# A change to a kernel

A Trainium2 kernel in raw Bass. Each change is traced through the code before it is run; then its result is given, and at the end why.

## The inputs

From the reference program:

~~~python
kernel_name = 'mk_xattn_ffn_d2_seqx_r8_87b434'
~~~

The reference program's inputs, by name, type and shape:

~~~text
x: float32 [32, 64, 512]
ctx_4096: float32 [32, 64, 512]
L0_xattn_Wq: float32 [512, 4096]
L0_xattn_bq: float32 [4096]
L0_xattn_Wkv: float32 [512, 2048]
L0_xattn_bkv: float32 [2048]
L0_xattn_Wo: float32 [4096, 512]
L0_xattn_bo: float32 [512]
L0_ffn_gate_w: float32 [512, 8]
L0_ffn_up_w: float32 [512, 1024]
L0_ffn_down_w: float32 [1024, 512]
L0_ffn_fc1_w: float32 [512, 256]
L0_ffn_fc2_w: float32 [256, 512]
L0_ffn_expert_w: float32 [256, 256]
L0_ffn_ln_gamma: float32 [512]
L0_ffn_ln_beta: float32 [512]
L1_xattn_wq: float32 [512, 512]
L1_xattn_wk: float32 [128, 512]
L1_xattn_wv: float32 [128, 512]
L1_xattn_wo: float32 [512, 512]
L1_xattn_ln_w: float32 [512]
L1_ffn_W_gate: float32 [512, 8]
L1_ffn_b_gate: float32 [8]
L1_ffn_W_e: float32 [8, 512, 512]
L1_ffn_b_e: float32 [8, 512]
~~~

## The kernel

This version passes the check below. Parts that the changes do not touch are left out, as marked.

~~~python
from collections import namedtuple
from contextlib import ExitStack
import concourse.bass as bass
from concourse import mybir
F32 = mybir.dt.float32
F16 = mybir.dt.float16
U32 = mybir.dt.uint32
ACT = mybir.ActivationFunctionType
ALU = mybir.AluOpType
AX = mybir.AxisListType
ds = bass.ds
P = 128
D = 512
KC = D // P
NTOK = 32 * 64
NT = NTOK // P
NC = 4
CH = NTOK // NC
TC = CH // P
BC = CH // 64
NG = 8
HG = 4
# ... lines 23 to 25 left out
NE = 8
# ... lines 27 to 37 left out
def w(eng, sem, value):
    if not (isinstance(value, int) and value <= 0):
        eng.wait_ge(sem, value)
# ... lines 41 to 43 left out
def build(nc, x, ctxT, wB, wX, biasB, bo, gam, bet, lnw, be, bg, w_split, out):
    with ExitStack() as stack:
        def sb(name, cols, dt=F16):
            return stack.enter_context(nc.sbuf_tensor(name, [P, cols], dt))[:, :]
        def sem(name):
            return stack.enter_context(nc.semaphore(name))
# ... lines 50 to 52 left out
        CT = sb("CT", NC * 2 * KC * CH).rearrange("p (c s k n) -> p c s k n", c=NC, s=2, k=KC)
# ... lines 54 to 57 left out
        R4 = sb("R4", 13312)
        R5 = sb("R5", 1024, F32)
        yn = sb("yn", D, F32)
# ... lines 61 to 77 left out
        def parts(region, off, k, n):
            return region[:, off:off + 2 * k * n].rearrange("p (s k n) -> p s k n", s=2, k=k)
        raw = R3.rearrange("p (s n) -> p s n", s=2)
        beb = R3.rearrange("p (e n) -> p e n", e=NE)
        xs = R4[:, 0:2048].rearrange("p (i s d) -> p i s d", i=2, s=2)
# ... lines 83 to 87 left out
        qT = R4[:, 2048:6144].rearrange("p (s b h l) -> p s b h l", s=2, b=BC, h=HG)
# ... lines 89 to 92 left out
        V = R4[:, 7168:9216].rearrange("p (b s d) -> p b s d", b=BC, s=2)
# ... lines 94 to 101 left out
        Wdn, Wex, Wfc2 = parts(R2, 10240, INT // P, D), parts(R2, 18432, LAT // P, LAT), parts(R2, 19456, LAT // P, D)
        Wg0, Wg1 = parts(g0w, 0, KC, NE), parts(g1w, 0, KC, NE)
        T1 = parts(R4, 2048, KC, CH)
        xlT, eoT = parts(R4, 6144, 2, CH), parts(R4, 8192, 2, CH)
        rel = R4[:, 10240:12288].bitcast(F32).rearrange("p (i n) -> p i n", i=2)
        h32 = R4[:, 12288:13312].bitcast(F32)
        hT = parts(R1, 8192, INT // P, CH)
        gamb, betb = R5[:, 0:D], R5[:, D:2 * D]
        bob = R5[:, 0:D]
# ... lines 111 to 116 stand in the diff
            return cols.rearrange("p (g j s d) -> p g j s d", g=NG, j=2, s=4)
        def qturned(cols):
            return cols.rearrange("p (b t l) -> p b t l", b=2, t=16)
        def kturned(cols):
            return cols.rearrange("p (g n) -> p g n", g=NG)
        def vhalves(cols):
            return cols.rearrange("p (b s n) -> p b s n", b=2, s=2)
# ... lines 124 to 131 left out
        tmp = R2[:, 18432:20480].bitcast(F32).rearrange("p (i n) -> p i n", i=2)
        acc = R2[:, 20480:21504].bitcast(F32)
        REST = Place(qs=heads(R4[:, 4096:6144]), PT=R4[:, 4096:6144], ks=kheads(R4[:, 6144:7168]), qT=qturned(R4[:, 7168:9216]),
                     kT=kturned(R4[:, 9216:10240]), V=vhalves(R4[:, 10240:10752]), E=exps(R4[:, 10752:12800].bitcast(F32)),
# ... lines 136 to 141 stand in the diff
        yn2 = R3[:, 1536:2048]
        y_last = R2[:, 15360:16384].bitcast(F32)
        T20 = parts(R1, 0, KC, P)
        TILE0 = Place(qs=heads(R1[:, 1024:3072]), PT=R1[:, 1024:3072], ks=kheads(R1[:, 3072:4096]), qT=qturned(R1[:, 4096:6144]),
                      kT=kturned(R1[:, 6144:7168]), V=vhalves(R1[:, 7168:7680]), E=exps(R3[:, 0:1024]),
                      PP=phalves(R3[:, 1024:2048].bitcast(F16)), on=R1[:, 7680:8192].bitcast(F32),
                      onh=ohalves(R3[:, 2048:2560]), oT=oturned(R3[:, 0:512]), yn=R1[:, 7168:8192].bitcast(F32),
                      b_q=2, b_kv=3, b_tq=(0, 1), b_tk=4, b_s=(2, 3), b_tp=((6, 7), (6, 7)), b_pv=4, b_to=5, b_y=4)
        def early(n):
            return isinstance(n, int) and n < 2
        def s_banks(n, b):
            return home(n).b_s if early(n) or b == 0 else (4, 5)
        def s_parts(n, b):
            if early(n):
# ... lines 156 to 164 stand in the diff
        be_in = {e: sem(f"be_in{e}") for e in range(0, NE, 2)}
        w_scaled, w_hi, w_lo = sem("w_scaled"), sem("w_hi"), sem("w_lo")
        w0_hi, w0_lo = sem("w0_hi"), sem("w0_lo")
        kv0_in, q0_in, o0_in, ctx0_in, bias_in = (sem(n) for n in ("kv0_in", "q0_in", "o0_in", "ctx0_in", "bias_in"))
        ctx_hi, ctx_lo = sem("ctx_hi"), sem("ctx_lo")
        id_zero, id_ready, bias_ready, bo_added = sem("id_zero"), sem("id_ready"), sem("bias_ready"), sem("bo_added")
        n_bn, n_mv, n_arg, n_ln, n_r0, n_a, n_a2, n_b, n_r = (sem("n_" + s) for s in "bn mv arg ln r0 a a2 b r".split())
        n_xn, n_hi, n_lo, n_turned, n_stored = (sem("n_" + s) for s in "xn hi lo turned stored".split())
        p_mm, p_hi, p_lo = sem("p_mm"), sem("p_hi"), sem("p_lo")
        s_mm, s_max, s_sub, s_exp, s_sum, s_rec, s_prob, s_phi, s_plo = (
            sem("s_" + s) for s in "mm max sub exp sum rec prob phi plo".split())
        t_in = [sem("t_in0"), sem("t_in1")]
        o_mm, o_hi, o_lo = sem("o_mm"), sem("o_hi"), sem("o_lo")
        y_mm, y_add = sem("y_mm"), sem("y_add")
        u_mm, u_rel, u_sq, u_hi, u_lo = (sem("u_" + s) for s in "mm rel sq hi lo".split())
        g_mm, g_top, g_sum = sem("g_mm"), sem("g_top"), sem("g_sum")
# ... lines 181 to 186 stand in the diff
            sem("b_" + s) for s in "s max sub exp sum rec phi plo".split())
        b_t, b_tev, b_o, b_on, b_ohi, b_olo = (sem("b_" + s) for s in "t tev o on ohi olo".split())
        a_to, a_toev, a_y, a_add = (sem("a_" + s) for s in "to toev y add".split())
        r_mm, r_lg, r_top, r_idx, r_f, r_m1, r_m2, r_mask = (sem("r_" + s) for s in "mm lg top idx f m1 m2 mask".split())
        e_mm, e_bias, e_rel, e_acc, x_done = (sem(s) for s in "e_mm e_bias e_rel e_acc x_done".split())
        z_ready = sem("z_ready")
        st_out = sem("st_out")
        z0_ready = sem("z0_ready")
        up_in, fc1_in, ex_in, dn_in, fc2_in = (sem(n) for n in ("up_in", "fc1_in", "ex_in", "dn_in", "fc2_in"))
        wq_in, wkv_in, wo_in, g1_in = sem("wq_in"), sem("wkv_in"), sem("wo_in"), sem("g1_in")
        we_in = [sem(f"we_in{e}") for e in range(NE)]
        waits_passed = sem("waits_passed")
        def alone(eng, sem_, value):
            eng.wait_ge(sem_, value)
# ... lines 201 to 204 left out
        def attn_stat(n):
            return n * 2 + 30 if not isinstance(n, int) or n > 1 else (28, 33)[n]
        def ffn_stat(n):
            return n * 2 + 35 if not isinstance(n, int) or n < NT - 2 else 48 + n
        def attn_turn(n):
            return n * 2 + 31 if not isinstance(n, int) or n > 0 else 28
# ... lines 211 to 216 left out
        def ffn_turn(n):
            return n * 2 + 34 if not isinstance(n, int) or n < NT - 1 else 63
# ... lines 219 to 223 left out
        def _(sp):
# ... lines 225 to 244 left out
            sp.dma_start(bgb, bg.broadcast_to([P, NE])).then_inc(const_in, 16)
# ... lines 246 to 259 left out
            def store(x, conv):
                sp.wait_ge(w_lo, conv + 1)
                dst = w_split[ds(x, 1)].rearrange("a p n -> (a p) n") if not isinstance(x, int) else w_split[x]
                sp.dma_start(dst, staged).then_inc(st_out, 16)
# ... lines 264 to 285 left out
            def ready(piece_, start, n, region, off, total, sem_, at=0):
                x = PIECES.index(piece_)
                src = w_split[x].rearrange("p (s n) -> p s n", s=2)[:, :, start:start + n]
                dst = region[:, off:off + 2 * total].rearrange("p (s n) -> p s n", s=2)[:, :, at:at + n]
                sp.dma_start(dst, src).then_inc(sem_, 16)
            def expert(e):
                ready(8 + e, 0, 2048, R1 if e < 4 else R2, 4096 * (e % 4), 2048, we_in[e])
# ... lines 293 to 306 left out
            sp.wait_ge(n_lo, NT + TC)
# ... lines 308 to 314 left out
            sp.wait_ge(a_kv, 2)
# ... lines 316 to 318 left out
            sp.wait_ge(n_lo, ffn_stat(0) + 1)
# ... lines 320 to 330 left out
            def blocks(cols):
                return cols.rearrange("p (k n) -> p k n", n=P)
            def turn_q(n):
# ... lines 334 to 340 stand in the diff
            def turn_p(n, b):
# ... lines 342 to 359 stand in the diff
        @block.gpsimd
        def _(pool):
            g = nc.gpsimd
# ... lines 363 to 366 left out
            g.iota(iota8, pattern=[[1, NE]], base=0, channel_multiplier=0,
# ... lines 368 to 399 left out
            g.memset(V[64:P, :, 1, :], 0.0).then_inc(z_ready, 1)
            pool.wait_ge(z_ready, 1)
# ... lines 402 to 431 left out
            pool.wait_ge(n_lo, NT)
            spare_piece(EX0, EX0 % 2, EX0 // 2 - 1, None, row_scale=lnwT)
            with pool.Fori(0, 3) as i:
                for par in range(2):
                    pool.wait_ge(y_mm, i * 32 + 16 * (par + 1))
# ... lines 437 to 447 left out
            g.memset(TILE0.ks[:, :, :, 3, :], 0.0).then_inc(z0_ready, 1)
            g.memset(TILE0.qs[:, :, 3, :], 0.0).then_inc(z0_ready, 1)
            pool.wait_ge(n_lo, attn_stat(0) + 1)
            pool.wait_ge(z0_ready, 2)
            g.memset(TILE0.V[64:P, :, 1, :], 0.0).then_inc(z0_ready, 1)
            pool.wait_ge(u_mm, 12 * NC)
            pool.wait_ge(g_mm, NC)
            pool.wait_ge(u_sq, 8 * NC)
            g.memset(REST.ks[:, :, :, 3, :], 0.0).then_inc(z_ready, 1)
# ... lines 457 to 462 stand in the diff
                    if e > 1:
                        pool.wait_ge(e_acc, n * (NE - 1) + e - 1)
                    g.tensor_tensor(acc, acc, tmp[:, e % 2, :], ALU.add).then_inc(e_acc, 1)
                pool.wait_ge(e_acc, n * (NE - 1) + NE - 1)
                xt = X[:, ds(n, 1), :].rearrange("p a d -> p (a d)")
                g.tensor_tensor(xt, xt, acc, ALU.add).then_inc(x_done, 1)
            add_experts(0)
            with pool.Fori(1, NT) as n:
# ... lines 471 to 505 left out
        def chunk_xn(dve, n, t, xt, buf):
            if t >= 2:
                dve.wait_ge(n_lo, n - 1)
            nc.vector.tensor_scalar(buf[:, t % 2, :], xt, cmv[:, t, 0:1], croot[:, 5 * TC + t:5 * TC + t + 1],
                                    ALU.subtract, ALU.mult).then_inc(n_xn, 1)
        def tile_lo(dve, n, par, src, turned=None):
            dve.wait_ge(n_hi, n + 1)
            w(dve, n_turned, n - 1 if turned is None else turned)
            nc.vector.tensor_tensor(xs[:, par, 1, :], src, xs[:, par, 0, :], ALU.subtract).then_inc(n_lo, 1)
        def tile_hi(act, n, par, src, turned=None):
            act.wait_ge(n_xn, n + 1)
            w(act, n_turned, n - 1 if turned is None else turned)
            nc.scalar.activation(xs[:, par, 0, :], src, ACT.Copy).then_inc(n_hi, 1)
        def tile_turn(pe, n, par, bank, stored):
            pe.wait_ge(n_lo, n + 1)
            w(pe, n_stored, stored)
            for sk in range(2 * KC):
                last = pe.transpose(banks16[bank][:, sk * P:(sk + 1) * P],
                                    xs[:, par, sk // KC, (sk % KC) * P:(sk % KC + 1) * P], ident)
            last.then_inc(n_turned, 1)
        def tile_store(act, n, bank, dst):
            act.wait_ge(n_turned, n + 1)
            nc.scalar.activation(dst, banks16[bank][:, 0:2 * KC * P].rearrange("p (a n) -> p a n", a=2 * KC),
                                 ACT.Copy).then_inc(n_stored, 1)
        def norm_stats(dve, n, par, xt, rms=False):
# ... lines 531 to 537 left out
        def norm_root(act, n, par):
            root(act, stat[:, 16 * par + 8:16 * par + 14], 1, tile_root(n), n_arg, n_ln, n_r0)
        def norm_apply(dve, n, par, xt, buf):
            s = stat[:, 16 * par:16 * par + 16]
            newton(dve, s[:, 8:14], 1, tile_root(n), n_r0, n_a, n_a2, n_b, n_r)
            nc.vector.tensor_scalar(buf, xt, s[:, 6:7], s[:, 13:14], ALU.subtract, ALU.mult).then_inc(n_xn, 1)
        def n_is_first(n):
            return isinstance(n, int) and n == 0
        def has(n, back):
            return not isinstance(n, int) or 0 <= n - back < NT
# ... lines 548 to 550 left out
        def _(pe):
# ... lines 552 to 633 left out
            def b_step(s, c, par, last, norm=None, split=None):
# ... lines 635 to 637 left out
                pe.wait_ge(p_lo, 6 if isinstance(s, int) and s == 0 else s * 6 + 5)
                b_scores(s, 0)
                b_scores(s, 1)
                early = isinstance(s, int) and s < 2
# ... lines 642 to 644 left out
                if last:
# ... lines 646 to 659 left out
                    pe.wait_ge(n_stored, norm + TC)
# ... lines 661 to 679 left out
                if early:
# ... lines 681 to 685 left out
                    pe.wait_ge(n_stored, norm + TC)
            pe.wait_ge(w0_lo, 1)
            pe.wait_ge(ctx_lo, 1)
            pe.wait_ge(z_ready, 1)
            for place, j in enumerate(FIRST):
                if place == 2:
                    for t in range(TC):
                        tile_turn(pe, t, t % 2, 2 + t % 2, t - 1)
                    pe.wait_ge(n_stored, TC)
# ... lines 695 to 701 left out
            pe.wait_ge(n_stored, 2 * TC)
# ... lines 703 to 710 left out
            def ffn_down(c, t):
                if t >= 2:
                    pe.wait_ge(f_y, c * TC + t - 1)
# ... lines 714 to 725 left out
            def ffn_chunk(c):
                n = chunk_first(c)
                ahead = c == 2
                for q in range(12):
# ... lines 730 to 732 left out
                    if ahead and q == 8:
                        for arrived in (wq_in, wkv_in, wo_in, g1_in):
                            pe.wait_ge(arrived, 16)
                        pe.wait_ge(f_y, c * TC)
                        project(0, ctx_tile(0), T20)
                for t in range(TC):
# ... lines 739 to 746 left out
                    if ahead and t == 2:
                        pe.wait_ge(n_stored, n + 3)
                        turn_k(0)
                    if t < 2:
                        for u in (2 * t, 2 * t + 1):
                            tile_turn(pe, n + u, u % 2, 4 + u % 2, n + (u - 1))
# ... lines 753 to 760 stand in the diff
                                                  for k in range(KC)], a_kv)
            def turn_q(n):
                pe.wait_ge(a_qlo, n + 1)
                pl = home(n)
                for t in range(16):
                    bank, k = pl.b_tq[t // 8], t % 8
                    last = pe.transpose(banks16[bank][:, k * P:(k + 1) * P],
                                        pl.qs[:, 2 * t:2 * t + 2].rearrange("p h s d -> p (h s d)"), ident)
# ... lines 769 to 774 left out
            def scores(n, b):
                if b == 0:
                    w(pe, a_add, n)
                    pe.wait_ge(a_kvhi, n + 1)
                    pe.wait_ge(a_klo, n + 1)
                    if n < 2:
                        pe.wait_ge(a_tqev, n + 1)
                        pe.wait_ge(a_tkev, n + 1)
                    else:
                        pe.wait_ge(k_in, (n - 1) * 16)
                elif n < 2:
                    pe.wait_ge(b_sub, n * 2 + 1)
                else:
                    pe.wait_ge(b_plo, n * 2)
                    pe.wait_ge(b_tev, 4)
                if n >= 2:
                    pe.wait_ge(q_in[b], (n - 1) * 16)
                pl = home(n)
                for blk in range(16):
                    j, g = blk % 2, blk // 2
                    rows = slice(64 * j, 64 * j + 48)
                    last = pe.matmul(banks[s_banks(n, b)[j]][:, g * 64:(g + 1) * 64],
                                     pl.qT[rows, b, 2 * g:2 * g + 2, :].rearrange("p t l -> p (t l)"),
                                     pl.kT[rows, g, b * 64:(b + 1) * 64], start=True, stop=True)
                last.then_inc(b_s, 1)
            def turn_p(n, b):
                pe.wait_ge(b_plo, n * 2 + b + 1)
                if b == 1:
                    pe.wait_ge(b_tev, n * 2 + 1)
                for blk in range(16):
                    last = pe.transpose(banks16[home(n).b_tp[b][blk // 8]][:, (blk % 8) * P:(blk % 8 + 1) * P],
                                        home(n).PP[:, blk].rearrange("p s m -> p (s m)"), ident)
                last.then_inc(b_t, 1)
            def weigh_v(n, b):
                if n < 2:
                    pe.wait_ge(b_tev, n * 2 + b + 1)
                else:
                    pe.wait_ge(pr_in, (n * 2 + b - 3) * 16)
                if b == 1 or n >= 2:
                    pe.wait_ge(b_on, n * 2 + b)
                pl = home(n)
                for blk in range(16):
# ... lines 817 to 823 stand in the diff
                for b in range(2):
                    for p in range(2):
                        for q in range(2):
                            k = b * 4 + p * 2 + q
                            last = pe.transpose(banks16[home(n).b_to][:, k * P:(k + 1) * P], home(n).onh[:, b, p, q * P:(q + 1) * P], ident)
                last.then_inc(a_to, 1)
            def output(n):
                pe.wait_ge(a_toev, n + 1)
                if 2 <= n < NT - 1:
                    pe.wait_ge(a_qlo, n + 2)
# ... lines 834 to 840 stand in the diff
                if isinstance(n, int) and n == 0:
                    pe.wait_ge(we_in[e], 16)
                    pe.wait_ge(f_y, NT)
                if not (isinstance(n, int) and n == 0 and e < 2):
# ... lines 845 to 890 stand in the diff
                pe.wait_ge(a_tqev, 1)
                ffn_job(c, 0)
                ffn_job(c, 1)
                ffn_job(c, 2)
                pe.wait_ge(f_y, c * TC)
                scores(0, 0)
# ... lines 897 to 919 left out
                pe.wait_ge(z_ready, 4)
# ... lines 921 to 924 left out
                scores(1, 0)
                ffn_down(c, 3)
                scores(1, 1)
                ffn_fc2(3)
            pe.wait_ge(up_in, 32)
# ... lines 930 to 949 stand in the diff
        @block.scalar
        def _(act):
            sc = nc.scalar
# ... lines 953 to 955 left out
            def w0_part(dst, src):
                sc.activation(dst, src, ACT.Copy, scale=WS).then_inc(w0_hi, 1)
# ... lines 958 to 960 left out
            sc.activation(CT[:, 0, 0].rearrange("p k n -> p (k n)"), raw[:, 1, :], ACT.Copy).then_inc(ctx_hi, 1)
# ... lines 962 to 964 left out
            def proj_hi(s, g, j, place=None):
                alone(act, p_mm, s * 6 + (j if place is None else place) + 1)
                if j < 4:
                    sc.activation(qT[:, 0, :, j, :], banks[j % 2].rearrange("p (b l) -> p b l", l=64), ACT.Identity, bias=bias_col(g * HG, j)).then_inc(p_hi, 1)
                elif j == 4:
                    sc.activation(kT[:, 0, :], banks[0], ACT.Identity, bias=bias_col(g, 32)).then_inc(p_hi, 1)
# ... lines 971 to 981 left out
            def b_step(s, g, gn, last, norm=None):
# ... lines 983 to 993 left out
                def exp(hf):
                    act.wait_ge(s_sub, s * 2 + hf + 1)
                    e = Eb[:, 8 * hf:8 * hf + 8, :]
                    sc.activation(e, e, ACT.Exp, scale=SC0).then_inc(s_exp, 1)
                def phi(hf):
                    act.wait_ge(s_prob, s * 2 + hf + 1)
                    w(act, t_in[hf], s * 16)
                    sc.activation(PPb[:, 8 * hf:8 * hf + 8, 0, :], Eb[:, 8 * hf:8 * hf + 8, :], ACT.Copy).then_inc(s_phi, 1)
# ... lines 1002 to 1027 left out
                early = isinstance(s, int) and s < NC - 1
# ... lines 1029 to 1034 left out
                if early:
# ... lines 1036 to 1039 left out
                    sc.activation(CT[:, s + 1, 0].rearrange("p k n -> p (k n)"), raw[:, s % 2, :], ACT.Copy).then_inc(ctx_hi, 1)
# ... lines 1041 to 1105 left out
            def job(c, q):
                kind, m = JOBS[q]
                act.wait_ge(u_mm, c * 12 + q + 1)
                if kind == UP:
                    sc.activation(rel[:, m % 2, :], banks[q % 2], ACT.Relu, scale=UN).then_inc(u_rel, 1)
                    act.wait_ge(u_sq, c * 8 + m + 1)
                    sc.activation(hT[:, 0, m, :], h32, ACT.Copy).then_inc(u_hi, 1)
                else:
                    dst = (xlT if kind == FC1 else eoT)[:, 0, m, :]
                    sc.activation(dst, banks[q % 2], ACT.Copy, scale=UN).then_inc(u_hi, 1)
# ... lines 1116 to 1149 left out
            def norm_store(n, buf):
                tile_store(act, n, 7, T2[buf].rearrange("p s k n -> p (s k) n"))
            def expert(n, e):
                act.wait_ge(e_bias, n * NE + e + 1)
                if e == 0:
                    act.wait_ge(r_mask, n + 1)
                    w(act, x_done, n)
                dst = acc if e == 0 else tmp[:, e % 2, :]
# ... lines 1158 to 1163 stand in the diff
                sc.activation(pl.qs[:, :, 2, :], q, ACT.Copy).then_inc(a_qhi, 1)
                act.wait_ge(a_kv, n + 1)
                k = banks[pl.b_kv][:, 0:P].rearrange("p (g d) -> p g d", g=NG)
                sc.activation(pl.ks[:, :, 0, 0, :], k, ACT.Copy)
# ... lines 1168 to 1174 stand in the diff
                pl = home(n)
                act.wait_ge(a_tq, n + 1)
                for h in range(2):
                    last = sc.activation(pl.qT[:, :, 8 * h:8 * h + 8, :].rearrange("p b t l -> p t b l"),
                                         banks16[pl.b_tq[h]].rearrange("p (t b l) -> p t b l", t=8, b=2), ACT.Copy)
                last.then_inc(a_tqev, 1)
            def turned_k(n):
                act.wait_ge(a_tk, n + 1)
                sc.activation(home(n).kT, banks16[home(n).b_tk].rearrange("p (t n) -> p t n", t=8), ACT.Copy).then_inc(a_tkev, 1)
# ... lines 1184 to 1202 left out
            def out_hi(n, b):
                act.wait_ge(b_on, n * 2 + b + 1)
                sc.activation(home(n).onh[:, b, 0, :], home(n).on, ACT.Copy).then_inc(b_ohi, 1)
            def turned_o(n):
                act.wait_ge(a_to, n + 1)
                for b in range(2):
                    last = sc.activation(home(n).oT[:, :, :, b * 64:(b + 1) * 64],
                                         banks16[home(n).b_to][:, b * 512:(b + 1) * 512].rearrange("p (s u l) -> p s u l", s=4, u=2),
                                         ACT.Copy)
                last.then_inc(a_toev, 1)
            def attn_step(n, buf):
                one, two, more = has(n, 1), has(n, 2), has(n, -1)
                exponentials(n, 0)
                if not two:
                    y_root(NT - 2)
# ... lines 1218 to 1258 stand in the diff
                job(c, 1)
                job(c, 2)
                job(c, 3)
# ... lines 1262 to 1286 left out
                act.wait_ge(n_lo, attn_stat(2) + 1)
# ... lines 1288 to 1291 left out
            attn_step(1, 1)
            for i in range(6):
                for k in range(2, 4):
                    attn_step(i * 2 + k, k % 2)
            for n in range(NT - 2, NT):
                attn_step(n, n % 2)
# ... lines 1298 to 1304 stand in the diff
        def _(dve):
            v = nc.vector
            def xn_of(n, t, tile):
                chunk_xn(dve, n, t, tile, xnB)
            def lo_of(n, t):
                tile_lo(dve, n, t % 2, xnB[:, t % 2, :])
            def w0_rest(n, dst, src, hi):
                dve.wait_ge(w0_hi, n)
                v.scalar_tensor_tensor(out=dst, in0=src, scalar=WS, in1=hi, op0=ALU.mult, op1=ALU.subtract).then_inc(w0_lo, 1)
            w0_rest(1, WBkv[0][:, 1].rearrange("p k n -> p (k n)"), raw_kv0, WBkv[0][:, 0].rearrange("p k n -> p (k n)"))
            dve.wait_ge(ctx_hi, 1)
            v.tensor_tensor(CT[:, 0, 1].rearrange("p k n -> p (k n)"), raw[:, 1, :],
                            CT[:, 0, 0].rearrange("p k n -> p (k n)"), ALU.subtract).then_inc(ctx_lo, 1)
# ... lines 1318 to 1335 left out
            def lo(dst, src, bias, hi, done):
                v.scalar_tensor_tensor(out=dst, in0=src, scalar=bias, in1=hi, op0=ALU.add, op1=ALU.subtract).then_inc(done, 1)
# ... lines 1338 to 1350 left out
            def b_step(s, c, g, gn, last, norm=None, first_again=False):
# ... lines 1352 to 1434 left out
                early = isinstance(s, int) and s < 2
# ... lines 1436 to 1453 left out
                if isinstance(s, int) and s < NC - 1:
                    proj(1)
                    dve.wait_ge(ctx_hi, s + 2)
                    v.tensor_tensor(CT[:, s + 1, 1].rearrange("p k n -> p (k n)"), raw[:, s % 2, :],
                                    CT[:, s + 1, 0].rearrange("p k n -> p (k n)"), ALU.subtract).then_inc(ctx_lo, 1)
# ... lines 1459 to 1516 left out
            def y_stats(n):
                dve.wait_ge(f_y, n + 1)
# ... lines 1519 to 1535 left out
            def job(c, q):
# ... lines 1537 to 1545 left out
                else:
                    dst = xlT if kind == FC1 else eoT
                    dve.wait_ge(u_hi, c * 12 + q + 1)
                    v.scalar_tensor_tensor(out=dst[:, 1, m, :], in0=banks[q % 2], scalar=UN,
                                           in1=dst[:, 0, m, :], op0=ALU.mult, op1=ALU.subtract).then_inc(u_lo, 1)
# ... lines 1551 to 1560 left out
            def y_of(c, t):
# ... lines 1562 to 1569 left out
                v.scalar_tensor_tensor(out=y_tile(n), in0=banks[bd], scalar=UN, in1=part, op0=ALU.mult, op1=ALU.add).then_inc(f_y, 1)
# ... lines 1571 to 1614 left out
            def mask_of(n):
                dve.wait_ge(r_mm, n + 1)
                v.scalar_tensor_tensor(out=lgt, in0=banks[7][:, 0:NE], scalar=UN, in1=bgb,
                                       op0=ALU.mult, op1=ALU.add).then_inc(r_lg, 1)
# ... lines 1619 to 1631 left out
            def expert(n, e):
                if isinstance(n, int) and n == 0 and e in (0, 2, 4):
                    dve.wait_ge(be_in[e], 16)
                    if e == 4:
                        dve.wait_ge(be_in[6], 16)
                dve.wait_ge(e_mm, n * NE + e + 1)
                if e == 2:
                    dve.wait_ge(e_rel, n * NE + 1)
                elif e > 2:
                    dve.wait_ge(e_acc, n * (NE - 1) + e - 2)
                else:
                    w(dve, e_acc, n * (NE - 1))
                v.scalar_tensor_tensor(out=tmp[:, e % 2, :], in0=banks[2 + e % 2], scalar=UN, in1=beb[:, e, :],
                                       op0=ALU.mult, op1=ALU.add).then_inc(e_bias, 1)
            def q_lo(n):
                pl = home(n)
# ... lines 1648 to 1656 stand in the diff
                for b in range(2):
                    h = slice(64 * b, 64 * b + 64)
                    last = v.scalar_tensor_tensor(out=V[0:64, b, 1, :], in0=banks[pl.b_kv][h, P:2 * P], scalar=UN,
                                                  in1=V[h, b, 0, :], op0=ALU.mult, op1=ALU.subtract)
                last.then_inc(a_klo, 1)
                alone(dve, a_klo, n + 1)
                v.tensor_copy(ks[:, :, 1, 0:3, :], ks[:, :, 0, 0:3, :]).then_inc(a_kdup, 1)
# ... lines 1664 to 1675 left out
            def row_sums(n, b):
                dve.wait_ge(b_exp if early(n) else b_phi, n * 2 + b + 1)
# ... lines 1678 to 1683 left out
            def probs_lo(n, b):
# ... lines 1685 to 1690 left out
                last.then_inc(b_plo, 1)
            def out_scale(n, b):
                pl = home(n)
# ... lines 1694 to 1697 left out
            def out_lo(n, b):
                pl = home(n)
                dve.wait_ge(b_ohi, n * 2 + b + 1)
                v.tensor_tensor(pl.onh[:, b, 1, :], pl.on, pl.onh[:, b, 0, :], ALU.subtract).then_inc(b_olo, 1)
            def add_out(n):
                dve.wait_ge(a_y, n + 1)
                xt = x_tile(n)
# ... lines 1705 to 1722 stand in the diff
                if two:
                    expert(n - 2, 7)
                else:
                    y_of(NC - 1, TC - 1)
                less_max(n, 1)
                if not two:
                    y_norm(NT - 2)
                    y_add_to_x(NT - 2)
                if one:
                    mask_of(n - 1)
                row_sums(n, 1)
                probs_lo(n, 1)
                if not two:
# ... lines 1736 to 1762 stand in the diff
                if one:
# ... lines 1764 to 1770 stand in the diff
                job(c, 1)
                job(c, 2)
                dve.wait_ge(w_lo, LAST_CONV)
# ... lines 1774 to 1812 left out
                norm_apply(dve, ffn_stat(0), 0, x_tile(0), TILE0.yn)
                y_norm(c * TC + 1)
                tile_lo(dve, ffn_stat(0), 0, TILE0.yn, attn_turn(1))
                y_add_to_x(c * TC + 1)
                y_of(c, 2)
                less_max(1, 0)
# ... lines 1819 to 1829 stand in the diff
            mask_of(NT - 1)
            for e in range(NE):
                expert(NT - 1, e)
# ... lines 1833 to 1872 left out
~~~

## The check

Each version is built for the chip and then run in the instruction-level simulator with its race detector on. The run must end, and the outputs must be finite and agree with the reference within bounds. A version can fail by a data race, a semaphore race, a deadlock, NaN or inf, wrong values, a read of memory that it has not written, or a refusal by the build. The simulator fills memory that was never written with NaN and refuses most reads of bytes that still belong to an earlier tile.

## Change 1, to the kernel above

~~~diff
--- before.py
+++ after.py
@@ -111,6 +111,8 @@
         We = [parts(R1 if e < 4 else R2, 4096 * (e % 4), KC, D) for e in range(NE)]
         Wq1, Wkv1, Wo1 = parts(AW, 0, KC, D), parts(AW, 4096, KC, 256), parts(AW, 6144, 4, D)
         T2 = [parts(R4, 2048, KC, P), parts(R4, 3072, KC, P)]
+        TA = parts(R4, 10752, KC, P)
+        CT0 = CT[:, 0].rearrange("p s k n -> p (s k n)")
         def heads(cols):
             return cols.rearrange("p (h s d) -> p h s d", h=32, s=4)
         def kheads(cols):
@@ -136,6 +138,8 @@
                      PP=phalves(R2[:, 16384:18432]), on=R4[:, 12800:13312].bitcast(F32), onh=ohalves(R5[:, 0:512]),
                      oT=oturned(R5[:, 512:1024]), yn=yn, b_q=0, b_kv=1, b_tq=(4, 5), b_tk=6, b_s=(0, 1),
                      b_tp=((4, 5), (4, 5)), b_pv=6, b_to=7, b_y=0)
+        V_odd = vhalves(R4[:, 11776:12288])
+        LATER = REST._replace(qs=heads(CT0[:, 0:2048]))
         TILE1 = REST._replace(qT=qturned(R3[:, 3072:4096].bitcast(F16)), kT=kturned(R3[:, 1024:1536].bitcast(F16)),
                               PP=phalves(R3[:, 2048:3072].bitcast(F16)), onh=ohalves(R2[:, 16384:17408].bitcast(F32)),
                               oT=oturned(R2[:, 17408:18432].bitcast(F32)), yn=R3[:, 2560:3072], b_tq=(5, 0), b_tk=1)
@@ -156,9 +160,11 @@
                 return [home(n).E[:, 8 * h:8 * h + 8, :] for h in range(2)]
             return [banks[i].rearrange("p (k m) -> p k m", m=64) for i in s_banks(n, b)]
         def home(n):
-            if isinstance(n, int) and n < 2:
-                return (TILE0, TILE1)[n]
-            return REST
+            if isinstance(n, int) and n < 3:
+                return (TILE0, TILE1, REST)[n]
+            return LATER
+        def v_home(n, odd):
+            return V_odd if odd and not early(n) else home(n).V
         raw_in = [sem("raw_in0"), sem("raw_in1")]
         x_in = [sem(f"x_in{c}") for c in range(NC)]
         const_in, gb_in, out_done = sem("const_in"), sem("gb_in"), sem("out_done")
@@ -181,6 +187,7 @@
         f_mm, f_rt, f_y, f_t, f_g, f_b, f_add = (sem("f_" + s) for s in "mm rt y t g b add".split())
         y_bn, y_mv, y_arg, y_ln, y_r0, y_a, y_a2, y_b, y_r = (sem("y_" + s) for s in "bn mv arg ln r0 a a2 b r".split())
         a_q, a_qhi, a_qlo, a_kv, a_kvhi, a_klo, a_kdup = (sem("a_" + s) for s in "q qhi qlo kv kvhi klo kdup".split())
+        fn_in, an_in = sem("fn_in"), sem("an_in")
         q_in, k_in, pr_in = [sem("q_in0"), sem("q_in1")], sem("k_in"), sem("pr_in")
         a_tq, a_tqev, a_tk, a_tkev = (sem("a_" + s) for s in "tq tqev tk tkev".split())
         b_s, b_max, b_sub, b_exp, b_sum, b_rec, b_phi, b_plo = (
@@ -334,7 +341,7 @@
                 sp.wait_ge(a_qlo, n + 1)
                 sp.wait_ge(b_s, n * 2)
                 for b in range(2):
-                    sp.dma_start_transpose(REST.qT[:, b], REST.qs[64 * b:64 * b + 64].rearrange("p h s d -> p (h s d)")).then_inc(q_in[b], 16)
+                    sp.dma_start_transpose(REST.qT[:, b], home(n).qs[64 * b:64 * b + 64].rearrange("p h s d -> p (h s d)")).then_inc(q_in[b], 16)
             def turn_k(n):
                 sp.wait_ge(a_kdup, n + 1)
                 sp.dma_start_transpose(REST.kT, REST.ks.rearrange("p g j s d -> p (g j s d)")).then_inc(k_in, 16)
@@ -342,18 +349,38 @@
                 sp.wait_ge(b_plo, n * 2 + b + 1)
                 sp.wait_ge(b_o, n * 2 + b)
                 sp.dma_start_transpose(blocks(REST.PT), REST.PP.rearrange("p k s m -> p (k s m)")).then_inc(pr_in, 16)
+            def turn_norm(n, sem_, par, dst):
+                sp.dma_start_transpose(dst.rearrange("p s k n -> p (s k) n"),
+                                       xs[:, par].rearrange("p s d -> p (s d)")).then_inc(sem_, 16)
+            def turn_ffn(n):
+                sp.wait_ge(n_lo, ffn_stat(n) + 1)
+                if n == 1:
+                    sp.wait_ge(a_kv, 3)
+                else:
+                    sp.wait_ge(e_mm, (n - 1) * NE)
+                turn_norm(n, fn_in, 0, T2[n % 2])
+            def turn_attn(n):
+                sp.wait_ge(n_lo, attn_stat(n) + 1)
+                sp.wait_ge(a_kv, n)
+                sp.wait_ge(b_plo, 4)
+                turn_norm(n, an_in, 1, TA)
             def store_out(n):
                 sp.wait_ge(x_done, n + 1)
                 sp.dma_start(out[n * P:(n + 1) * P, :], X[:, n, :]).then_inc(out_done, 16)
             turn_q(2)
             turn_k(2)
+            turn_attn(3)
             for n in range(2, NT):
+                turn_ffn(n - 1)
                 turn_p(n, 0)
                 store_out(n - 2)
                 turn_p(n, 1)
                 if n < NT - 1:
                     turn_q(n + 1)
                     turn_k(n + 1)
+                if n < NT - 2:
+                    turn_attn(n + 2)
+            turn_ffn(NT - 1)
             store_out(NT - 2)
             store_out(NT - 1)
             sp.wait_ge(out_done, 16 * NT)
@@ -457,6 +484,10 @@
             g.memset(REST.qs[:, :, 3, :], 0.0).then_inc(z_ready, 1)
             pool.wait_ge(z_ready, 3)
             g.memset(REST.V[64:P, :, 1, :], 0.0).then_inc(z_ready, 1)
+            pool.wait_ge(z_ready, 4)
+            pool.wait_ge(b_plo, 4)
+            g.memset(V_odd[64:P, :, 1, :], 0.0).then_inc(z_ready, 1)
+            pool.wait_ge(z_ready, 5)
             def add_experts(n):
                 for e in range(1, NE):
                     pool.wait_ge(e_rel, n * NE + e + 1)
@@ -753,8 +784,10 @@
                 pe.wait_ge(n_stored, n + TC)
             def project(n, ctx_t, tt):
                 pl = home(n)
-                pe.wait_ge(n_stored, attn_turn(n) + 1)
-                if n >= 3:
+                if n < 3:
+                    pe.wait_ge(n_stored, attn_turn(n) + 1)
+                else:
+                    pe.wait_ge(an_in, (n - 2) * 16)
                     pe.wait_ge(b_plo, n * 2 - 1)
                 group3(banks[pl.b_q], [(lambda p, k=k: tt[:, p, k, :], lambda p, k=k: Wq1[:, p, k, :]) for k in range(KC)], a_q)
                 group3(banks[pl.b_kv][:, 0:256], [(lambda p, k=k: ctx_t(p, k), lambda p, k=k: Wkv1[:, p, k, :])
@@ -817,7 +850,7 @@
                     g = blk % NG
                     for p in range(2):
                         last = pe.matmul(banks[pl.b_pv][:, blk * 16:(blk + 1) * 16], pl.PT[:, blk * P:(blk + 1) * P],
-                                         pl.V[:, b, p, g * 16:(g + 1) * 16], start=(p == 0), stop=(p == 1))
+                                         v_home(n, n % 2)[:, b, p, g * 16:(g + 1) * 16], start=(p == 0), stop=(p == 1))
                 last.then_inc(b_o, 1)
             def turn_o(n):
                 pe.wait_ge(b_olo, n * 2 + 2)
@@ -834,7 +867,11 @@
                 group3(banks[home(n).b_y], [(lambda p, qu=qu: home(n).oT[:, 2 * p + qu // 2, qu % 2, :], lambda p, qu=qu: Wo1[:, p, qu, :])
                                   for qu in range(4)], a_y)
             def gate(n, tt):
-                pe.wait_ge(n_stored, ffn_turn(n) + 1)
+                if n < 1:
+                    pe.wait_ge(n_stored, ffn_turn(n) + 1)
+                else:
+                    pe.wait_ge(fn_in, n * 16)
+                    pe.wait_ge(a_toev, n + 1)
                 group3(banks[7][:, 0:NE], [(lambda p, k=k: tt[:, p, k, :], lambda p, k=k: Wg1[:, p, k, :])
                                            for k in range(KC)], r_mm)
             def expert(n, e, tt):
@@ -845,46 +882,52 @@
                     pe.wait_ge(e_bias, n * NE + e - 1 if e > 0 else n * NE)
                 group3(banks[2 + e % 2], [(lambda p, k=k: tt[:, p, k, :], lambda p, k=k: We[e][:, p, k, :])
                                           for k in range(KC)], e_mm)
-            def attn_step(n, buf, ctx_t):
-                one, two, more = has(n, 1), has(n, 2), has(n, -1)
-                if two:
-                    expert(n - 2, 6, T2[buf])
-                    scores(n, 1)
-                    expert(n - 2, 7, T2[buf])
+            def step_one(ctx_t):
+                n = 1
+                pe.wait_ge(f_y, NT - 1)
+                tile_turn(pe, ffn_stat(0), 0, 7, ffn_turn(0))
+                turn_p(n, 0)
+                gate(0, T2[0])
+                expert(0, 0, T2[0])
+                pe.wait_ge(r_lg, n)
+                tile_turn(pe, attn_stat(2), 1, 7, attn_turn(2))
+                weigh_v(n, 0)
+                expert(0, 1, T2[0])
+                turn_p(n, 1)
+                project(2, ctx_t, T2[1])
+                weigh_v(n, 1)
+                expert(0, 2, T2[0])
+                turn_o(n)
+                expert(0, 3, T2[0])
+                output(n)
+                expert(0, 4, T2[0])
+                scores(2, 0)
+                expert(0, 5, T2[0])
+            def attn_step(n, ctx_t):
+                more = n < NT - 1
+                last, this = T2[n % 2], T2[1 - n % 2]
+                expert(n - 2, 6, last)
+                scores(n, 1)
+                expert(n - 2, 7, last)
+                gate(n - 1, this)
+                expert(n - 1, 0, this)
+                if more:
+                    project(n + 1, ctx_t, TA)
                 else:
-                    pe.wait_ge(f_y, NT - 1)
-                if one:
-                    tile_turn(pe, ffn_stat(n - 1), 0, 7, ffn_turn(n - 1))
-                if not two:
-                    turn_p(n, 0)
-                if one:
-                    gate(n - 1, T2[1 - buf])
-                    expert(n - 1, 0, T2[1 - buf])
+                    expert(n - 1, 1, this)
+                weigh_v(n, 0)
+                expert(n - 1, 1 if more else 2, this)
                 if more:
-                    pe.wait_ge(r_lg, n)
-                    tile_turn(pe, attn_stat(n + 1), 1, 7, attn_turn(n + 1))
-                weigh_v(n, 0)
-                if one:
-                    expert(n - 1, 1, T2[1 - buf])
-                if not two:
-                    turn_p(n, 1)
-                if more:
-                    project(n + 1, ctx_t, T2[buf])
-                else:
-                    expert(n - 1, 2, T2[1 - buf])
+                    expert(n - 1, 2, this)
                 weigh_v(n, 1)
-                if one:
-                    expert(n - 1, 2 if more else 3, T2[1 - buf])
-                if not more:
-                    pe.wait_ge(r_lg, n)
+                expert(n - 1, 3, this)
+                pe.wait_ge(r_lg, n)
                 turn_o(n)
-                if one:
-                    expert(n - 1, 3 if more else 4, T2[1 - buf])
+                expert(n - 1, 4, this)
                 output(n)
                 if more:
-                    expert(n - 1, 4, T2[1 - buf])
                     scores(n + 1, 0)
-                expert(n - 1, 5, T2[1 - buf])
+                expert(n - 1, 5, this)
             def ctx_tile(n):
                 return lambda p, k: CT[:, n // TC, p, k, (n % TC) * P:(n % TC + 1) * P]
             def ffn_last(c):
@@ -930,20 +973,19 @@
             for c in range(NC - 1):
                 ffn_chunk(c)
             ffn_last(NC - 1)
-            attn_step(1, 1, ctx_tile(2))
+            step_one(ctx_tile(2))
             for e in (6, 7):
                 pe.wait_ge(we_in[e], 16)
             for i in range(3):
                 for k in range(2, 6):
                     ch, t = (k + 1) // TC, (k + 1) % TC
-                    attn_step(i * 4 + k, k % 2, lambda p, kc, ch=ch, t=t: CT[:, ds(i + ch, 1), p, kc, t * P:(t + 1) * P]
+                    attn_step(i * 4 + k, lambda p, kc, ch=ch, t=t: CT[:, ds(i + ch, 1), p, kc, t * P:(t + 1) * P]
                               .rearrange("p a n -> p (a n)"))
             for n in range(NT - 2, NT):
-                attn_step(n, n % 2, ctx_tile(n + 1) if n < NT - 1 else None)
+                attn_step(n, ctx_tile(n + 1) if n < NT - 1 else None)
             n = NT - 1
             for e in (6, 7):
                 expert(n - 1, e, T2[1 - n % 2])
-            tile_turn(pe, ffn_stat(n), 0, 7, ffn_turn(n))
             gate(n, T2[n % 2])
             for e in range(NE):
                 expert(n, e, T2[n % 2])
@@ -1158,6 +1200,8 @@
                 sc.activation(dst, tmp[:, e % 2, :], ACT.Relu, scale=msk[:, 16 + e:17 + e]).then_inc(e_rel, 1)
             def project_hi(n):
                 pl = home(n)
+                if n == 3:
+                    act.wait_ge(a_kv, n + 1)
                 act.wait_ge(a_q, n + 1)
                 q = banks[pl.b_q].rearrange("p (h d) -> p h d", h=32)
                 sc.activation(pl.qs[:, :, 0, :], q, ACT.Copy)
@@ -1168,7 +1212,7 @@
                 sc.activation(pl.ks[:, :, 0, 1, :], k, ACT.Copy)
                 for b in range(2):
                     for half in range(2):
-                        last = sc.activation(pl.V[64 * half:64 * half + 64, b, 0, :],
+                        last = sc.activation(v_home(n, n % 2)[64 * half:64 * half + 64, b, 0, :],
                                              banks[pl.b_kv][64 * b:64 * b + 64, P:2 * P], ACT.Copy, scale=UN)
                 last.then_inc(a_kvhi, 1)
             def turned_q(n):
@@ -1218,41 +1262,52 @@
                 if two:
                     expert(n - 2, 5)
                     expert(n - 2, 6)
-                if one:
-                    norm_store(ffn_turn(n - 1), 1 - buf)
+                if not two:
+                    norm_store(ffn_turn(0), 0)
                 if two:
                     expert(n - 2, 7)
                 if not two:
                     turned_p(n, 0)
                 exponentials(n, 1)
-                if more:
-                    norm_store(attn_turn(n + 1), buf)
-                out_hi(n, 0)
-                if one:
+                if not two:
+                    norm_store(attn_turn(2), 1)
+                if two:
                     expert(n - 1, 0)
-                if not two:
+                    if more:
+                        project_hi(n + 1)
+                    else:
+                        expert(n - 1, 1)
+                    out_hi(n, 0)
+                    if more:
+                        expert(n - 1, 1)
+                        if has(n, -2):
+                            norm_root(act, attn_stat(n + 2), 1)
+                    expert(n - 1, 2)
+                    out_hi(n, 1)
+                else:
+                    out_hi(n, 0)
+                    expert(0, 0)
                     y_root(NT - 1)
-                if one:
-                    expert(n - 1, 1)
-                if not two:
+                    expert(0, 1)
                     turned_p(n, 1)
-                if has(n, -2):
                     norm_root(act, attn_stat(n + 2), 1)
-                out_hi(n, 1)
-                if more:
+                    out_hi(n, 1)
                     act.wait_ge(b_o, n * 2 + 2)
                     project_hi(n + 1)
-                if one:
-                    expert(n - 1, 2)
+                    expert(0, 2)
                 turned_o(n)
                 if has(n, -2):
-                    tile_hi(act, attn_stat(n + 2), 1, yn, attn_turn(n + 1) + 1)
+                    if two:
+                        act.wait_ge(an_in, (n - 1) * 16)
+                    tile_hi(act, attn_stat(n + 2), 1, yn, attn_turn(2) + 1)
                 if one:
                     expert(n - 1, 3)
                 norm_root(act, ffn_stat(n), 0)
                 if one:
                     expert(n - 1, 4)
-                tile_hi(act, ffn_stat(n), 0, yn, ffn_turn(n - 1) + 1 if one else 33)
+                if two:
+                    act.wait_ge(fn_in, (n - 1) * 16)
+                tile_hi(act, ffn_stat(n), 0, yn, ffn_turn(0) + 1)
             def ffn_last(c):
                 job(c, 0)
                 y_root(c * TC - 1)
@@ -1298,7 +1353,6 @@
             n = NT - 1
             for e in (5, 6, 7):
                 expert(n - 1, e)
-            norm_store(ffn_turn(n), n % 2)
             for e in range(NE):
                 expert(n, e)
         @block.vector
@@ -1648,9 +1702,11 @@
                 dve.wait_ge(a_qhi, n + 1)
                 v.tensor_tensor(pl.qs[:, :, 1, :], banks[pl.b_q].rearrange("p (h d) -> p h d", h=32), pl.qs[:, :, 0, :],
                                 ALU.subtract).then_inc(a_qlo, 1)
-            def kv_lo(n):
+            def kv_lo(n, odd=False):
                 pl = home(n)
-                ks, V = pl.ks, pl.V
+                ks, V = pl.ks, v_home(n, odd)
+                if odd:
+                    dve.wait_ge(z_ready, 5)
                 dve.wait_ge(a_kvhi, n + 1)
                 v.tensor_tensor(ks[:, :, 0, 2, :], banks[pl.b_kv][:, 0:P].rearrange("p (g d) -> p g d", g=NG),
                                 ks[:, :, 0, 0, :], ALU.subtract)
@@ -1705,18 +1761,15 @@
                 v.scalar_tensor_tensor(out=xt, in0=banks[home(n).b_y], scalar=UN2, in1=xt, op0=ALU.mult, op1=ALU.add).then_inc(a_add, 1)
                 alone(dve, a_add, n + 1)
                 norm_stats(dve, ffn_stat(n), 0, xt, False)
-            def attn_step(n):
+            def attn_step(n, odd):
                 one, two, more = has(n, 1), has(n, 2), has(n, -1)
                 if two:
                     less_max(n, 0)
+                    ffn_lo(n - 1)
+                    expert(n - 2, 5)
+                    expert(n - 2, 6)
                 else:
                     y_stats(NT - 2)
-                if two:
-                    expert(n - 2, 5)
-                if two:
-                    ffn_lo(n - 1)
-                if two:
-                    expert(n - 2, 6)
                 row_sums(n, 0)
                 reciprocals(n, 0)
                 probs_lo(n, 0)
@@ -1736,27 +1789,33 @@
                     y_stats(NT - 1)
                 if one:
                     expert(n - 1, 0)
+                if two and more:
+                    q_lo(n + 1)
+                if two and not more:
+                    expert(n - 1, 1)
                 out_scale(n, 0)
                 out_lo(n, 0)
                 reciprocals(n, 1)
-                if one:
+                if two and more:
+                    kv_lo(n + 1, not odd)
+                if more:
                     expert(n - 1, 1)
                 if not two:
                     y_norm(NT - 1)
                     y_add_to_x(NT - 1)
                 if has(n, -2):
                     norm_stats(dve, attn_stat(n + 2), 1, x_tile(n + 2), True)
+                if two:
+                    expert(n - 1, 2)
                 out_scale(n, 1)
                 out_lo(n, 1)
-                if more:
+                if not two:
                     q_lo(n + 1)
-                if one:
                     expert(n - 1, 2)
-                if more:
                     kv_lo(n + 1)
                 if has(n, -2):
                     norm_apply(dve, attn_stat(n + 2), 1, x_tile(n + 2), yn)
-                    tile_lo(dve, attn_stat(n + 2), 1, yn, attn_turn(n + 1) + 1)
+                    tile_lo(dve, attn_stat(n + 2), 1, yn, 0)
                 if one:
                     expert(n - 1, 3)
                 add_out(n)
@@ -1764,7 +1823,7 @@
                     expert(n - 1, 4)
                 norm_apply(dve, ffn_stat(n), 0, x_tile(n), yn)
             def ffn_lo(n):
-                tile_lo(dve, ffn_stat(n), 0, yn, ffn_turn(n - 1) + 1 if has(n, 1) else 33)
+                tile_lo(dve, ffn_stat(n), 0, yn, 0)
             def ffn_last(c):
                 job(c, 0)
                 y_stats(c * TC - 1)
@@ -1819,11 +1878,12 @@
             for c in range(NC - 1):
                 ffn_chunk(c)
             ffn_last(NC - 1)
-            attn_step(1)
-            with dve.Fori(2, NT - 2) as n:
-                attn_step(n)
-            attn_step(NT - 2)
-            attn_step(NT - 1)
+            attn_step(1, True)
+            with dve.Fori(0, NT // 2 - 2) as i:
+                for k in range(2):
+                    attn_step(i * 2 + (2 + k), k == 1)
+            attn_step(NT - 2, False)
+            attn_step(NT - 1, True)
             ffn_lo(NT - 1)
             for e in (5, 6, 7):
                 expert(NT - 2, e)
~~~

### Trace

1. Hunks in order.
- Names: `TA` = R4 10752:11776, `CT0` = CT chunk 0 (4096 columns), `V_odd` = R4 11776:12288, `LATER` = REST with qs in CT0 0:2048.
- `home`: n=2 gives REST, n≥3 or symbolic gives LATER. `v_home` is new, as are the semaphores `fn_in` and `an_in`.
- SP: `turn_ffn` and `turn_attn` transpose xs by DMA into T2/TA.
- Pool: a fifth z_ready memset.
- PE: `project` and `gate` wait on DMA. Step 1 is split off and later steps are reordered.
- Act: norm stores dropped after step 1, `project_hi` moved early without the b_o wait.
- DVE: q_lo and kv_lo moved early, the loop unrolled by two.

2. Space and overlap. `parts(R4, 10752, KC, P)` takes 2*4*128 = 1024 columns and ends at 11776, and V_odd's 512 end at 12288. REST.on starts at 12800 and REST.V ends at 10752. The only printed attention overlap is E at 10752:12800. `s_parts` uses E only when early and PSUM banks otherwise. TILE1.E is last needed by probs_lo(1,1), b_plo = 4. `turn_attn` has `sp.wait_ge(b_plo, 4)`, and the V_odd memset has the same wait. Act's first V_odd write follows project(3), which waits b_plo ≥ 5. The bodies of exponentials and row_sums are partly left out.

3. Does LATER.qs destroy context still in use? Tiles 0..3 read CT chunk 0. project_hi(3) has `act.wait_ge(a_kv, n + 1)`, a value of 4, which project(3)'s final group raises. Matmuls complete in order, so the q group is done too. Tile 4 onwards reads chunk 1 and up: k=3 gives ch=1, t=0.

4. LATER.qs slot 3 has no memset. It holds old context, which was written by the ctx_hi copies, so it is finite. After the turn it sits in rows 48:64 and 112:128, while scores reads `slice(64 * j, 64 * j + 48)`. It never enters a product.

5. Reuse of qs for n=4: the previous turn_q(3) must have read it. scores(3,0) and scores(3,1) wait q_in[0] and q_in[1] ≥ 32, then PE runs project(4), whose a_q Act awaits. The old b_o wait protected PT, which aliases REST.qs. LATER.qs is elsewhere, so for n≥3 that hazard is gone. For n=2, turn_p(2,0) over REST.qs has the waits it had before, and its relation to turn_q(2) is untouched by the diff.

6. V parity. Even tiles from 2 use REST.V, odd tiles from 3 use V_odd. Its last reader, weigh_v(2,1), precedes project(4) in PE order, so a_q covers it. project_hi(5) against weigh_v(3,1) is the same. DVE: i=0,k=0 is n=2, odd False, so kv_lo(3, True). k=1 is n=3, giving kv_lo(4, False). i=5,k=1 is n=13. Then 14 with False gives kv_lo(15, True). PE and Act use n%2 with the same result. The zero half: z_ready counts 1, 3, 4, 5, and kv_lo(odd) waits 5. scores(3,0) waits a_klo ≥ 4, which carries that to PE.

7. Attention norm path. turn_attn(3) waits n_lo ≥ 37, since attn_stat(3)=36, and a_kv ≥ 3, then an_in = 16. project(3) waits (3-2)*16 = 16. turn_attn(n) over TA waits a_kv ≥ n, so project(n-1) has read it. xs par 1 reuse: tile_hi for tile n+2 waits an_in ≥ (n-1)*16, the count after turn_attn(n+1). At n=2 that is 16, at n=13 it is 192 = turn_attn(14). In step 1 the wait is n_turned ≥ 36, the PE turn of tile 2. DVE's tile_lo with turned 0 still waits n_hi, which follows Act's wait.

8. FFN path. ffn_stat(1)=37, so turn_ffn(1) waits n_lo ≥ 38 and a_kv ≥ 3, because project(2) reads T2[1]. turn_ffn(2) waits e_mm ≥ 8, meaning expert(0,7) has read T2[0]. turn_ffn(15) waits n_lo ≥ 64 and e_mm ≥ 112, the end of tile 13, the last user of T2[1]. gate(n) waits fn_in ≥ 16n. tile_hi(ffn n) waits (n-1)*16, so only one fn_in DMA is outstanding. Likewise one an_in DMA, and a partial count from a later DMA cannot satisfy an earlier wait. The Trainium skill's DMA page warns of exactly that sharing; these waits close it.

9. Is the DMA transpose legal? It is 2-byte, 128 partitions, into SBUF, issued from SP, with starts on 32-byte multiples (10752*2). All printed transposes stay on SP, so no second printed crossbar stream exists. Output block sk matches the former `p (s k) n` store order.

10. Bank 7. gate(n) now waits a_toev ≥ n+1, so turned_o(n) has read it; turn_o(n) waits r_lg ≥ n, so the logits of n-1 were read. For gate(1) the tile_turn data was stored because project(2) waited n_stored ≥ 36. Banks 0/1: project(3) waits b_plo ≥ 5, output(2) waits a_qlo ≥ 4, scores(3,0) waits a_klo and a_kvhi ≥ 4.

11. Can step 2 block?
- SP: turn_q(2), turn_k(2), turn_attn(3), turn_ffn(1), turn_p(2,0), store_out(0), turn_p(2,1), turn_q(3), turn_k(3), turn_attn(4).
- turn_ffn(1) needs DVE ffn_lo(1), which needs less_max(2,0) and Act's last tile_hi of step 1. Those need scores(2,0), and q_in/k_in are already issued.
- DVE q_lo(3) needs Act project_hi(3), which needs project(3), which needs an_in 16 and probs_lo(2,0). Act reaches project_hi(3) after expert(1,0), which DVE issued earlier.
- DVE out_lo(2,0) needs out_hi(2,0), after project_hi(3), which needs nothing later from DVE.
- DVE expert(1,2) precedes out_scale(2,1), and PE issues that product before weigh_v(2,1). Act has the same order.
- turn_attn(4) needs tile_lo in step 2. Act's tile_hi there needs only an_in 16.
- Pool's b_plo ≥ 4 wait precedes add_experts(0), while DVE reaches probs_lo(1,1) before expert(0,0). No cycle.

12. Last trips. At n=15 PE runs experts 0,1, weigh_v, 2, weigh_v, 3, turn_o, 4, output, 5. DVE runs 0,1,2,3,4 and Act the same, 0 and 1 before the first out step and 2 before the second. SP's turn_ffn(15) follows turn_p(15,1); ffn_lo(15) comes after DVE's step 15, when Act's fn_in ≥ 224 is met by turn_ffn(14). At n=14 no attn turn is made for 16, as `n < NT - 2` is false.

13. PP reuse after the removed b_o wait: Act still passes turned_o(n), whose a_to comes after weigh_v(n,1), which waited pr_in. The wait between the two halves of one tile is in omitted lines that the diff leaves alone. Step 1 on PE is the old order with the flags folded in.

14. Weighing. No fault stands. The riskiest new access is Act's early write of tile 3's q over CT0, closed by `act.wait_ge(a_kv, n + 1)`. Next is TA/V_odd over TILE1.E, closed by the b_plo ≥ 4 waits. Residual doubt lies in the omitted exponentials and row_sums lines and the semaphore total. The forecast is that it passes.

Verdict before the run: it passes the check (chance of passing: 82 in 100).

### Result

The version passed the check.

## Why change 1 passed

A near version failed with a data race:

~~~text
RaceCondition: Serialization hazard (Pool instruction with Q7 core 0 writing SBUF partitions 64-79 then Pool instruction with Q7 core 4 writing SBUF partitions 64-79): the earlier instruction is Pool instruction #244 and engine Pool is only synchronized with Pool instructions through #243 when the current instruction issues; two Q7 cores both reading, or both writing, the same 16 SBUF partitions at the same time can corrupt data and hang the Pool engine (seen on trn2 hardware). Make the Pool engine wait for the earlier instruction's completion before it issues the current one.
Earlier instruction:
[cut]
~~~

From that version to this one:

~~~diff
--- before.py
+++ after.py
@@ -485,6 +485,8 @@
             pool.wait_ge(z_ready, 3)
             g.memset(REST.V[64:P, :, 1, :], 0.0).then_inc(z_ready, 1)
+            pool.wait_ge(z_ready, 4)
             pool.wait_ge(b_plo, 4)
             g.memset(V_odd[64:P, :, 1, :], 0.0).then_inc(z_ready, 1)
+            pool.wait_ge(z_ready, 5)
             def add_experts(n):
                 for e in range(1, NE):
~~~

The easiest place to break was the new Pool memset `g.memset(V_odd[64:P, :, 1, :], 0.0)`. Its operand starts at partition 64, so Q7 core 0 writes partitions 64-79. The next Pool compute work, `g.tensor_tensor(acc, acc, tmp[:, e % 2, :], ALU.add)`, spans all partitions, so core 4 serves 64-79. Different bytes do not help: the message forbids two cores both writing the same 16 partitions at once. The Trainium skill's GPSIMD page adds that consecutive Pool instructions are no barrier between cores.

`pool.wait_ge(z_ready, 5)` keeps the order. The near version lacks it and the wait for 4; its message names core 0, then core 4, on 64-79, with Pool synchronized only through #243. Likely #244 is the V_odd memset and the later one the first expert add, since the message does not name the lines.

The older REST.V memset has the same shape. In the kernel before the change, PE's `pe.wait_ge(z_ready, 4)` ahead of the experts reached Pool through e_mm, e_bias and `pool.wait_ge(e_rel, n * NE + e + 1)`. That chain stops at 4. `pool.wait_ge(b_plo, 4)` precedes the V_odd memset and cannot cover its completion. The wait for 4 joins two memsets that both start at 64, so it likely does not decide this pair; neither wait was removed alone (not run).

On a chip. No chip run of this version is shown, and a pass in the simulator leaves that open.

The trace in hindsight. The forecast was right, but no step tested the hazard that the near version hit. Step 6 came nearest: it counted z_ready to 5 for DVE and PE, not for Pool's own next instruction. Steps 3, 6, 7 and 8 soundly closed CT0, V parity and the norm DMAs.

Step 11 is false in "Act's tile_hi there needs only an_in 16": `tile_hi` also waits n_xn ≥ attn_stat(4)+1 = 39 and n_turned ≥ 36; neither makes a cycle.

Steps 2, 13 and 14 leaned on left-out lines. The result settles, for the simulator, the doubt about exponentials and row_sums and the semaphore total.

To carry over. When a Pool instruction whose operand starts at partition 64 is added, find the next Pool instruction with another start partition and check that Pool waits, directly or through other engines, for a count that proves the added one complete, or has an explicit drain between the two.
